# A change to a kernel

A Trainium2 kernel in raw Bass. Each change is traced through the code before it is run; then its result is given, and at the end why.

## The inputs

The reference program's inputs, by name, type and shape:

~~~text
x: float32 [2, 1024, 2048]
ctx_4096: float32 [2, 2048, 2048]
g_xattn: float32 [1]
g_ffn: float32 [1]
L0_xattn_x1_scale: float32 [1]
L0_xattn_x1_zp: float32 [1]
L0_xattn_x2_scale: float32 [1]
L0_xattn_x2_zp: float32 [1]
L0_ffn_U: float32 [2048, 512]
L0_ffn_S: float32 [512]
L0_ffn_V: float32 [2048, 512]
~~~

## The kernel

This version passes the check below. Parts that the changes do not touch are left out, as marked.

~~~python
import concourse.bass as bass
from concourse import mybir
from contextlib import ExitStack
def gated_block_program(nc, x, ctx_in, g_xattn, g_ffn, s1, z1, s2, z2, U, S, V, out):
    f32, bf16, f16, i32 = mybir.dt.float32, mybir.dt.bfloat16, mybir.dt.float16, mybir.dt.int32
    ALU, ACT, AX = mybir.AluOpType, mybir.ActivationFunctionType, mybir.AxisListType
    P = 128
    NB, SEQ, D = x.shape
    RANK = V.shape[1]
    KT = D // P
    RT = RANK // P
    W = 512
    NQ = D // W
    TB = SEQ // P
    NT = NB * TB
    CK = 2
    CQ = KT // CK
    CB = NQ * CQ
    NST = 4
    EPS = 1e-5
    MAGIC = 1.5 * 2.0 ** 23
    XS = 2.0 ** 9
    WS = 2.0 ** 14
    HS = 2.0 ** -15
# ... lines 25 to 27 left out
    V_k = V.rearrange("(k p) r -> p k r", p=P)
    U_o = U.rearrange("(o p) r -> p o r", p=P)
    es = ExitStack()
    with es:
        def sb(name, shape, dt):
            return es.enter_context(nc.sbuf_tensor(name, shape, dt))
        def sem(name):
            return es.enter_context(nc.semaphore(name))
# ... lines 36 to 41 left out
        xT_lo = sb("xT_lo", [P, KT, P], f16)
        piece = sb("piece", [P, 3, W], f32)
        qn = sb("qn", [P, 2, W], bf16)
        stage = sb("stage", [P, NST, CK, W], f32)
# ... lines 46 to 50 left out
        ones_f = sb("ones_f", [P, P], f32)
        ones_b = sb("ones_b", [P, P], bf16)
        par = sb("par", [P, 6], f32)
        s_col = sb("s_col", [P, RT], f32)
# ... lines 55 to 60 left out
        bvec = sb("bvec", [P, 2, 2], f32)
        ssq = sb("ssq", [P, 8 + 2 * NQ], f32)
        wsc = sb("wsc", [P, 1 + NQ, 5], f32)
        us_scale = sb("us_scale", [P, NQ, RT], f32)
        cy = sb("cy", [P, NQ], f32)
        def bank(name):
            return es.enter_context(nc.psum_tensor(name, [P, W], f32))
        acc = [bank("acc0"), bank("acc1")]
        hP = bank("hP")
        yP = [bank("y0"), bank("y1")]
        T = [bank("t0"), bank("t1"), bank("t2")]
        v_raw = u_hl[:, :, :, :, :].rearrange("p n r a w -> p (n r) (a w)").bitcast(f32)
        s_all = xT_hi[:, 0:2 * RT, :].rearrange("p k w -> p (k w)").bitcast(f32)
        junk = qn[:, :, :].rearrange("p a w -> p (a w)")
        (C_R1, C_R2, C_C1, C_C2, C_MC1, C_MC2, C_F1, C_F2, C_A, C_AF1, C_AF2, C_AFF, C_TG1, C_TG2,
         C_T0, C_SMAX, C_SMIN, C_TV) = [const[:, i:i + 1] for i in range(18)]
        P_S1, P_Z1, P_S2, P_Z2, P_G1, P_G2 = [par[:, i:i + 1] for i in range(6)]
        par_in = sem("par_in")
        x_in = sem("x_in")
        s_in = sem("s_in")
        stage_in = [sem(f"stage_in{i}") for i in range(NST)]
        v_in = sem("v_in")
        y_stored = sem("y_stored")
        setup_ready = sem("setup_ready")
        tanh_ready = sem("tanh_ready")
        const_step = sem("const_step")
        ctx_scaled = sem("ctx_scaled")
        ctx_round = sem("ctx_round")
# ... lines 89 to 102 left out
        t_read = sem("t_read")
# ... lines 104 to 113 left out
        sq_done = sem("sq_done")
        norm_sum = sem("norm_sum")
        norm_step = sem("norm_step")
# ... lines 117 to 120 left out
        def base(u):
            return 2 * NQ + (2 * NQ + 1) * u - (NQ if u == NT - 1 else 0)
        def x_piece(u, p):
            return base(u) + p
        def h_piece(u):
            return base(u) + NQ
        def q_piece(t, j):
            return NQ * t + j if t < 2 else base(t - 2) + NQ + 1 + j
        def s1_unit(t, n):
            b, m = t // TB, t % TB
            return NQ * TB * b + (2 * n + m if m < 2 else NQ * m + n)
        def stage_count(c):
            extra = (D // P // CK) // NST if c >= CB else 0
            return 16 * (c // NST + 1 + extra)
        NU = D // P // CK
        N_CONST = 16
        NORM_STEPS = 7
        def boundary_chunks(u):
            b, n = u // TB + 1, u % TB - (TB - 2)
            return list(range(CB * b + CQ * n, CB * b + CQ * (n + 1))) if b < NB and n >= 0 else []
        has_s1 = lambda u: u % TB not in (0, TB - 1)
        has_last = lambda u: u % TB != TB - 1
        def unit_bank(t, n):
            m = t % TB
            return (yP, acc)[n % 2][m] if m < 2 else acc[s1_unit(t, n) % 2]
        def colsum_bank(b, n):
            return acc[0] if b > 0 and n == 0 else hP
        xq = lambda t, n: ring[:, t % 3, n * W:(n + 1) * W]
        tiles_of = lambda b: (TB * b, TB * b + 1)
        block = es.enter_context(nc.Block())
        @block.gpsimd
        def _(pool):
            nc.gpsimd.memset(ident_f[:, :], 0.0)
            nc.gpsimd.memset(ident_b[:, :], 0.0)
            nc.gpsimd.memset(ones_f[:, :], 1.0)
            nc.gpsimd.memset(ones_b[:, :], 1.0).then_inc(setup_ready, 1)
            pool.wait_ge(setup_ready, 1)
            for m in (ident_f, ident_b):
                nc.gpsimd.affine_select(out=m[:, :], in_=m[:, :], compare_op=ALU.not_equal, fill=1.0,
                                        base=0, pattern=[[-1, P]], channel_multiplier=1)\
                    .then_inc(setup_ready, 1)
        @block.sync
        def _(sp):
            def load_x(t):
                if t >= 3:
                    sp.wait_ge(y_stored, 32 * (t - 2))
                if t >= 1:
                    sp.wait_ge(x_in, 16 * t)
                sp.dma_start(ring[:, t % 3, :], x_rows[t * P:(t + 1) * P, :]).then_inc(x_in, 16)
            def load_chunks(b, n, first=0, end=CQ):
                for i in range(first, end):
                    c = CB * b + CQ * n + i
                    if NST <= c < CB or c >= CB + NST:
                        sp.wait_ge(q2_ready, c - NST + 1)
                    elif c >= CB:
                        sp.wait_ge(ut_done, NQ * RT)
                    sp.dma_start(stage[:, c % NST, :, :],
                                 ctx_k[b, :, CK * i:CK * i + CK, n * W:(n + 1) * W])\
                        .then_inc(stage_in[c % NST], 16)
            for i, a in enumerate((s1, z1, s2, z2, g_xattn, g_ffn)):
                with nc.allow_non_contiguous_dma(reason="one scalar to all partitions"):
                    sp.dma_start(par[:, i:i + 1], a.rearrange("(o a) -> o a", o=1).to_broadcast([P, 1]))\
                        .then_inc(par_in, 16)
            with nc.allow_non_contiguous_dma(reason="512 scales"):
                sp.dma_start(s_col[:, :], S.rearrange("(r p) -> p r", p=P)).then_inc(par_in, 16)
            load_x(0)
            load_chunks(0, 0)
            load_x(1)
            load_chunks(0, 1)
            for i in range(4):
                sp.dma_start(v_raw[:, 4 * i:4 * i + 4, :], V_k[:, 4 * i:4 * i + 4, :]).then_inc(v_in, 16)
            sp.dma_start(s_all, S.rearrange("(o a) -> o a", o=1).to_broadcast([P, RANK])).then_inc(s_in, 16)
            load_chunks(0, 2)
            load_chunks(0, 3)
            load_x(2)
            for i in range(NU):
                if i < NST:
                    sp.wait_ge(q2_ready, CB - NST + i + 1)
                else:
                    sp.wait_ge(ut_done, RT * ((i - NST) // 2 + 1))
                sp.dma_start(stage[:, i % NST, :, :], U_o[:, CK * i:CK * i + CK, :])\
                    .then_inc(stage_in[i % NST], 16)
            for u in range(NT - 3):
                if u % TB == TB - 2:
# ... lines 205 to 212 left out
        def _(pe):
            def q_transpose(t, j):
                i = q_piece(t, j)
                pe.wait_ge(q_ready, NQ * t + j + 1)
                if i >= 3:
                    pe.wait_ge(t_read, i - 2)
                dst = T[i % 3][:, 0:W // 2].bitcast(bf16)
                for k in range(4):
                    mm = nc.tensor.transpose(dst[:, k * P:(k + 1) * P], qn[:, j % 2, k * P:(k + 1) * P], ident_b[:, :])
                mm.then_inc(t_written, 1)
            def f_transpose(i):
                pe.wait_ge(t_read, i - 2)
                for k in range(4):
                    mm = nc.tensor.transpose(T[i % 3][:, k * P:(k + 1) * P], piece[:, i % 3, k * P:(k + 1) * P],
                                             ident_f[:, :])
                mm.then_inc(t_written, 1)
            def x_transpose(u, p):
                pe.wait_ge(xs_ready, NQ * u + p + 1)
                f_transpose(x_piece(u, p))
            def colsum(b, n, k0=0, k1=KT):
                if k0 == 0 and b > 0 and n == 0:
                    pe.wait_ge(x1_ready, NQ * TB * b)
                if k0 == 0 and b > 0 and n == 1:
                    pe.wait_ge(h_evac, TB * b)
                if k0 == 0 and n > 0:
                    pe.wait_ge(corr_ready, NQ * b + n)
                for k in range(k0, k1):
                    if k % CK == 0:
                        pe.wait_ge(q2_ready, CB * b + CQ * n + k // CK + 1)
                    mm = nc.tensor.matmul(colsum_bank(b, n)[:, :], ones_b[:, :], q2[:, n, k, :],
                                          start=(k == 0), stop=(k == KT - 1))
                if k1 == KT:
                    mm.then_inc(colsum_done, 1)
            def s1_part(t, n, k0, k1):
                i, b, m = s1_unit(t, n), t // TB, t % TB
                if k0 == 0:
                    pe.wait_ge(t_read, q_piece(t, NQ - 1) + 1)
                    if m >= 2:
                        pe.wait_ge(x1_ready, i - 1)
                    elif n >= 2:
                        pe.wait_ge(x1_ready, s1_unit(t, n - 2) + 1)
                    elif b > 0 and n == 0:
                        pe.wait_ge(y_ready, NQ * TB * b)
                    elif b > 0:
                        pe.wait_ge(x1_ready, NQ * TB * b)
                        pe.wait_ge(corr_ready, NQ * b + 1)
                    if i == 8:
                        pe.wait_ge(split_lo, 2 * KT)
                for k in range(k0, k1):
                    mm = nc.tensor.matmul(unit_bank(t, n)[:, :], qT[:, t % 2, k, :], q2[:, n, k, :],
                                          start=(k == 0), stop=(k == KT - 1))
                if k1 == KT:
                    mm.then_inc(s1_done, 1)
            def mm3(u, k0=0, k1=KT):
                if k0 == 0:
                    pe.wait_ge(corr_ready, NQ * (u // TB + 1))
                    if u == 0:
                        pe.wait_ge(split_lo, KT)
                    else:
                        pe.wait_ge(h_evac, u)
                for k in range(k0, k1):
                    if k % 4 == 0:
                        pe.wait_ge(t_read, x_piece(u, k // 4) + 1)
                    nc.tensor.matmul(hP[:, :], xT_hi[:, k, :], v_hl[:, k, 0, :], start=(k == 0), stop=False)
                    nc.tensor.matmul(hP[:, :], xT_hi[:, k, :], v_hl[:, k, 1, :], start=False, stop=False)
                    mm = nc.tensor.matmul(hP[:, :], xT_lo[:, k, :], v_hl[:, k, 0, :], start=False, stop=(k == KT - 1))
                if k1 == KT:
                    mm.then_inc(mm3_done, 1)
            def mm4(u, n):
                i = NQ * u + n
                if n == 0:
                    pe.wait_ge(t_read, h_piece(u) + 1)
                if u % TB == 0 and n < 2:
                    pe.wait_ge(x1_ready, s1_unit(u + 1, 2) + 1)
                if u == 0:
                    pe.wait_ge(split_lo, KT + RT * NQ if n < 2 else KT + RT * (n + 1))
                if i >= 2:
                    pe.wait_ge(y_ready, i - 1)
                for r in range(RT):
                    nc.tensor.matmul(yP[i % 2][:, :], hT_hi[:, r, :], u_hl[:, n, r, 0, :], start=(r == 0), stop=False)
                    nc.tensor.matmul(yP[i % 2][:, :], hT_hi[:, r, :], u_hl[:, n, r, 1, :], start=False, stop=False)
                    mm = nc.tensor.matmul(yP[i % 2][:, :], hT_lo[:, r, :], u_hl[:, n, r, 0, :],
                                          start=False, stop=(r == RT - 1))
                mm.then_inc(y_done, 1)
            def pair(b):
                t0, t1 = tiles_of(b)
                if b == 0:
                    pe.wait_ge(setup_ready, 3)
                    for j in range(NQ):
                        q_transpose(t0, j)
                for n in range(NQ):
                    if b == 0 or n > 0:
                        colsum(b, n)
                    if b == 0 and n == 2:
                        pe.wait_ge(sq_done, 8)
                        nc.tensor.matmul(T[2][:, 0:8], ones_f[:, :], ssq[:, 0:8], start=True, stop=True)\
                            .then_inc(norm_sum, 1)
                    s1_part(t0, n, 0, KT)
                    if b == 0 and n == 0:
                        for j in range(NQ):
                            q_transpose(t1, j)
                    if n < NQ - 1:
                        s1_part(t1, n, 0, KT)
            def u_norm(n):
                pe.wait_ge(sq_done, 8 + 2 * n + 2)
                if n == 0:
                    pe.wait_ge(x1_ready, s1_unit(0, NQ - 1) + 1)
                    pe.wait_ge(x1_ready, s1_unit(1, 2) + 1)
                else:
                    pe.wait_ge(norm_step, NORM_STEPS * n + 1)
                nc.tensor.matmul(acc[0][:, 0:2], ones_f[:, :], ssq[:, 8 + 2 * n:10 + 2 * n], start=True, stop=True)\
                    .then_inc(norm_sum, 1)
            def u_transpose(n, rs):
                for r in rs:
                    q = RT * n + r
                    if q >= 2:
                        pe.wait_ge(split_lo, KT + q - 1)
                    for k in range(4):
                        i = 2 * n + k // 2
                        mm = nc.tensor.transpose(yP[q % 2][:, k * P:(k + 1) * P],
                                                 stage[:, i % NST, k % 2, r * P:(r + 1) * P], ident_f[:, :])
                    mm.then_inc(ut_done, 1)
            def stage2_block(u):
                t = u + 1
                if has_s1(u):
                    for n in range(NQ - 1):
                        s1_part(t, n, 0, KT)
                        x_transpose(u, n)
                    x_transpose(u, NQ - 1)
                else:
                    if u == 0:
                        pe.wait_ge(norm_step, 1)
                    for p in range(NQ):
                        x_transpose(u, p)
                if u == 0:
                    u_norm(0)
                    for n in range(NQ):
                        u_transpose(n, (0, 1))
                        mm3(u, 4 * n, 4 * n + 2)
                        if n + 1 < NQ:
                            u_norm(n + 1)
                        u_transpose(n, (2, 3))
                        mm3(u, 4 * n + 2, 4 * n + 4)
                else:
                    mm3(u)
                fill = None
                if has_last(u):
                    fill = lambda k0, k1: s1_part(t, NQ - 1, k0, k1)
                elif u + 1 < NT:
                    fill = lambda k0, k1: colsum(u // TB + 1, 0, k0, k1)
                if fill:
                    fill(0, KT // 2)
                pe.wait_ge(h_evac, u + 1)
                f_transpose(h_piece(u))
                if fill:
                    fill(KT // 2, KT)
                q = u + 2 < NT
                for n in range(NQ):
                    mm4(u, n)
                    if q and n < 2:
                        q_transpose(u + 2, n)
                    if q and n == 2:
                        q_transpose(u + 2, 2)
                        q_transpose(u + 2, 3)
# ... lines 377 to 381 left out
        def _(act):
            def chunks(cs):
                for c in cs:
                    act.wait_ge(stage_in[c % NST], stage_count(c))
                    a = stage[:, c % NST, :, :]
                    nc.scalar.activation(a, a, ACT.Relu, bias=P_Z2, scale=C_R2).then_inc(ctx_scaled, 1)
            def sqrt1(t):
                act.wait_ge(ln1_step, 6 * t + 2)
                nc.scalar.activation(ln1[:, 3:4], ln1[:, 2:3], ACT.Sqrt).then_inc(ln1_sqrt, 1)
            def sqrt2(u):
                act.wait_ge(ln2_step, 6 * u + 2)
                nc.scalar.activation(ln2[:, u % 2, 3:4], ln2[:, u % 2, 2:3], ACT.Sqrt).then_inc(ln2_sqrt, 1)
            def relu(t, j):
                i = q_piece(t, j)
                act.wait_ge(ln1_step, 6 * t + 6)
                if i >= 3:
                    act.wait_ge(t_written, i - 2)
                nc.scalar.activation(piece[:, i % 3, :], xq(t, j), ACT.Relu, bias=ln1[:, 6:7], scale=ln1[:, 5:6])\
                    .then_inc(q_relu, 1)
            def centre(t, j):
                i = q_piece(t, j)
                act.wait_ge(q_round, NQ * t + j + 1)
                if NQ * t + j >= 2:
                    ip = q_piece(t, j - 2) if j >= 2 else q_piece(t - 1, j + 2)
                    act.wait_ge(t_written, ip + 1)
                if t >= 2:
                    act.wait_ge(row_step, 2 * (t - 1))
                if t == 2 and j < 2:
                    act.wait_ge(sq_done, 8 + 2 * NQ)
                nc.scalar.activation(qn[:, j % 2, :], piece[:, i % 3, :], ACT.Identity, bias=C_MC1,
                                     accum_out=r1p[:, t % 2, j:j + 1]).then_inc(q_ready, 1)
            def hi(i, dst):
                act.wait_ge(t_written, i + 1)
                nc.scalar.activation(dst, T[i % 3][:, :], ACT.Copy).then_inc(t_hi, 1)
            def h_out(u):
                i = h_piece(u)
                act.wait_ge(mm3_done, u + 1)
                act.wait_ge(t_written, i - 2)
                nc.scalar.activation(piece[:, i % 3, :], hP[:, :], ACT.Copy, scale=HS).then_inc(h_evac, 1)
            def square(i, src):
                if i:
                    act.wait_ge(sq_done, i)
                nc.scalar.activation(junk, src.rearrange("p k w -> p (k w)"), ACT.Square, accum_out=ssq[:, i:i + 1])\
                    .then_inc(sq_done, 1)
            def norm_root(w):
                act.wait_ge(norm_step, NORM_STEPS * w + 1)
                nc.scalar.activation(wsc[:, w, 1:2], wsc[:, w, 0:1], ACT.Sqrt).then_inc(norm_sqrt, 1)
            def v_high(i):
                act.wait_ge(norm_step, NORM_STEPS)
                nc.scalar.activation(v_hl[:, i, 0, :], v_raw[:, i, :], ACT.Copy, scale=wsc[:, 0, 3:4])\
                    .then_inc(split_hi, 1)
            def u_squares(n):
                for i in (2 * n, 2 * n + 1):
                    act.wait_ge(stage_in[i % NST], 16 * (CB // NST + i // NST + 1))
                    square(8 + i, stage[:, i % NST, :, :])
            def u_high(n):
                act.wait_ge(norm_step, NORM_STEPS * (n + 2))
                for r in range(RT):
                    q = RT * n + r
                    act.wait_ge(split_lo, KT)
                    act.wait_ge(ut_done, q + 1)
                    nc.scalar.activation(u_hl[:, n, r, 0, :], yP[q % 2][:, :], ACT.Copy, scale=us_scale[:, n, r:r + 1])\
                        .then_inc(split_hi, 1)
            def pair(b):
                t0, t1 = tiles_of(b)
                if b == 0:
                    act.wait_ge(par_in, 16 * 7)
                    nc.scalar.activation(C_TG1, P_G1, ACT.Tanh).then_inc(tanh_ready, 1)
                    nc.scalar.activation(C_TG2, P_G2, ACT.Tanh).then_inc(tanh_ready, 1)
                    act.wait_ge(const_step, N_CONST)
                    quantise(t0, range(0, CQ))
                    quantise(t1, range(CQ, 2 * CQ))
                    act.wait_ge(v_in, 64)
                    act.wait_ge(t_written, q_piece(t1, NQ - 1) + 1)
                    for i in range(CQ):
                        chunks([2 * CQ + i])
                        square(i, v_raw[:, 2 * i:2 * i + 2, :])
                    chunks([3 * CQ, 3 * CQ + 1])
                    norm_root(0)
                    for i in range(2, CQ):
                        v_high(2 * i - 4)
                        v_high(2 * i - 3)
                        chunks([3 * CQ + i])
                    for i in range(2 * CQ - 4, KT):
                        v_high(i)
                else:
                    chunks(range(CB * b + 2 * CQ, CB * b + CB))
                sqrt2(t0)
            def quantise(t, cs):
                chunks(cs[0:2])
                sqrt1(t)
                chunks(cs[2:3])
                for j in range(3):
                    relu(t, j)
                chunks(cs[3:4])
                centre(t, 0)
                centre(t, 1)
                chunks(cs[4:5])
                relu(t, 3)
                centre(t, 2)
                chunks(cs[5:6])
                centre(t, 3)
                chunks(cs[6:8])
            def stage2_block(u):
                q, t = u + 2 < NT, u + 2
                for p in range(NQ):
                    hi(x_piece(u, p), xT_hi[:, 4 * p:4 * p + 4, :].rearrange("p k w -> p (k w)"))
                if u == 0:
                    u_squares(0)
                    norm_root(1)
                    for n in range(NQ):
                        if n + 1 < NQ:
                            u_squares(n + 1)
                        u_high(n)
                        if n + 1 < NQ:
                            norm_root(n + 2)
                if q:
                    sqrt1(t)
                chunks(boundary_chunks(u)[:5])
                h_out(u)
                hi(h_piece(u), hT_hi[:, :, :].rearrange("p k w -> p (k w)"))
                if q:
                    for j in range(3):
                        relu(t, j)
                    centre(t, 0)
                    centre(t, 1)
                if has_last(u):
                    sqrt2(u + 1)
                if q:
                    relu(t, 3)
                    centre(t, 2)
                    centre(t, 3)
                chunks(boundary_chunks(u)[5:])
                for hf in range(2):
                    act.wait_ge(y_ready, NQ * u + 2 * hf + 2)
                    act.dma_start(out_rows[u * P:(u + 1) * P, hf * D // 2:(hf + 1) * D // 2],
                                  ring[:, u % 3, hf * D // 2:(hf + 1) * D // 2]).then_inc(y_stored, 16)
            for b in range(NB):
                pair(b)
                for u in range(TB * b, TB * b + TB):
                    stage2_block(u)
            act.wait_ge(y_stored, 32 * NT)
        const_steps = [0]
        @block.vector
        def _(dve):
            ts, stt, tt = nc.vector.tensor_scalar, nc.vector.scalar_tensor_tensor, nc.vector.tensor_tensor
            def step(ins):
                const_steps[0] += 1
                ins.then_inc(const_step, 1)
                dve.wait_ge(const_step, const_steps[0])
            def constants():
                dve.wait_ge(par_in, 16 * 7)
                for s, r in ((P_S1, C_R1), (P_S2, C_R2)):
                    step(nc.vector.reciprocal(r, s))
                for z, c, mc, f in ((P_Z1, C_C1, C_MC1, C_F1), (P_Z2, C_C2, C_MC2, C_F2)):
                    step(ts(C_T0, z, 0.0, 255.0, ALU.max, ALU.min))
                    step(ts(mc, C_T0, MAGIC, None, ALU.add))
                    step(ts(c, mc, MAGIC, None, ALU.subtract))
                    step(tt(f, z, c, ALU.subtract))
                    step(ts(mc, mc, -1.0, None, ALU.mult))
                dve.wait_ge(tanh_ready, 2)
                step(stt(C_A, C_TG1, P_S1, P_S2, ALU.mult, ALU.mult))
                step(stt(C_AF1, C_A, -1.0, C_F1, ALU.mult, ALU.mult))
                step(stt(C_AF2, C_A, -1.0, C_F2, ALU.mult, ALU.mult))
                step(stt(C_AFF, C_AF1, -float(D), C_F2, ALU.mult, ALU.mult))
            def largest_s():
                dve.wait_ge(s_in, 16)
                step(nc.vector.tensor_reduce(C_SMAX, s_all, AX.X, ALU.max))
                step(nc.vector.tensor_reduce(C_SMIN, s_all, AX.X, ALU.min))
                step(stt(C_SMAX, C_SMIN, -1.0, C_SMAX, ALU.mult, ALU.max))
            def stats1(t):
                s = 6 * t
                dve.wait_ge(x_in, 16 * (t + 1))
                if t >= 1:
                    dve.wait_ge(q_relu, NQ * t)
                for n in range(NQ):
                    ins = nc.vector.bn_stats(st1[:, n, :], xq(t, n))
                ins.then_inc(ln1_step, 1)
                dve.wait_ge(ln1_step, s + 1)
                nc.vector.bn_aggr(ln1[:, 0:2], st1[:, :, :]).then_inc(ln1_agg, 1)
                dve.wait_ge(ln1_agg, t + 1)
                ts(ln1[:, 2:3], ln1[:, 1:2], EPS, None, ALU.add).then_inc(ln1_step, 1)
                dve.wait_ge(ln1_sqrt, t + 1)
                nc.vector.reciprocal(ln1[:, 4:5], ln1[:, 3:4]).then_inc(ln1_step, 1)
                dve.wait_ge(ln1_step, s + 3)
                stt(ln1[:, 7:8], ln1[:, 4:5], ln1[:, 2:3], ln1[:, 4:5], ALU.mult, ALU.mult).then_inc(ln1_step, 1)
                dve.wait_ge(ln1_step, s + 4)
                ts(ln1[:, 7:8], ln1[:, 7:8], -0.5, 1.5, ALU.mult, ALU.add).then_inc(ln1_agg2, 1)
                dve.wait_ge(ln1_agg2, 2 * t + 1)
                stt(ln1[:, 5:6], ln1[:, 4:5], C_R1, ln1[:, 7:8], ALU.mult, ALU.mult).then_inc(ln1_step, 1)
                dve.wait_ge(ln1_step, s + 5)
                stt(ln1[:, 7:8], ln1[:, 0:1], -1.0, ln1[:, 5:6], ALU.mult, ALU.mult).then_inc(ln1_agg2, 1)
                dve.wait_ge(ln1_agg2, 2 * t + 2)
                tt(ln1[:, 6:7], ln1[:, 7:8], P_Z1, ALU.add).then_inc(ln1_step, 1)
            def stats2(u):
                s, v = 6 * u, ln2[:, u % 2, :]
                dve.wait_ge(st2_ready, s1_unit(u, NQ - 1) + 1)
                nc.vector.bn_aggr(v[:, 0:2], st2[:, u % 2, :, :]).then_inc(ln2_step, 1)
                dve.wait_ge(ln2_step, s + 1)
                ts(v[:, 2:3], v[:, 1:2], EPS, None, ALU.add).then_inc(ln2_step, 1)
                dve.wait_ge(ln2_sqrt, u + 1)
                nc.vector.reciprocal(v[:, 4:5], v[:, 3:4]).then_inc(ln2_step, 1)
                dve.wait_ge(ln2_step, s + 3)
                stt(v[:, 7:8], v[:, 4:5], v[:, 2:3], v[:, 4:5], ALU.mult, ALU.mult).then_inc(ln2_step, 1)
                dve.wait_ge(ln2_step, s + 4)
                ts(v[:, 6:7], v[:, 7:8], -0.5, 1.5, ALU.mult, ALU.add).then_inc(ln2_step, 1)
                dve.wait_ge(ln2_step, s + 5)
                stt(v[:, 5:6], v[:, 4:5], XS, v[:, 6:7], ALU.mult, ALU.mult).then_inc(ln2_step, 1)
            def chunk(c):
                b, n, i = c // CB, c % CB // CQ, c % CQ
                a = stage[:, c % NST, :, :]
                dve.wait_ge(ctx_scaled, c + 1)
                ts(a, a, 255.0, MAGIC, ALU.min, ALU.add).then_inc(ctx_round, 1)
                dve.wait_ge(ctx_round, c + 1)
                if b > 0 and i == 0:
                    dve.wait_ge(s1_done, s1_unit(TB * b - 1, n) + 1)
                ts(q2[:, n, CK * i:CK * i + CK, :], a, C_MC2, None, ALU.add).then_inc(q2_ready, 1)
            def column_correction(b, n):
                dve.wait_ge(colsum_done, NQ * b + n + 1)
                ts(corr[:, n * W:(n + 1) * W], colsum_bank(b, n)[:, :], C_AF1, C_AFF, ALU.mult, ALU.add).then_inc(corr_ready, 1)
            def row_correction(t):
                dve.wait_ge(q_ready, NQ * (t + 1))
                nc.vector.tensor_reduce(bvec[:, t % 2, 0:1], r1p[:, t % 2, :], AX.X, ALU.add).then_inc(row_step, 1)
                dve.wait_ge(row_step, 2 * t + 1)
                tt(bvec[:, t % 2, 1:2], bvec[:, t % 2, 0:1], C_AF2, ALU.mult).then_inc(row_step, 1)
            def x1_unit(t, n):
                i = s1_unit(t, n)
                dve.wait_ge(row_step, 2 * t + 2)
                dve.wait_ge(q_relu, NQ * (t + 1))
                dve.wait_ge(corr_ready, NQ * (t // TB) + n + 1)
                stt(xq(t, n), xq(t, n), bvec[:, t % 2, 1:2], corr[:, n * W:(n + 1) * W], ALU.add, ALU.add)\
                    .then_inc(xc_ready, 1)
                dve.wait_ge(xc_ready, i + 1)
                dve.wait_ge(s1_done, i + 1)
                stt(xq(t, n), unit_bank(t, n)[:, :], C_A, xq(t, n), ALU.mult, ALU.add).then_inc(x1_ready, 1)
                dve.wait_ge(x1_ready, i + 1)
                nc.vector.bn_stats(st2[:, t % 2, n, :], xq(t, n)).then_inc(st2_ready, 1)
            def norm_piece(u, p):
                i = x_piece(u, p)
                if p == 0:
                    dve.wait_ge(ln2_step, 6 * u + 6)
                dve.wait_ge(t_written, i - 2)
                ts(piece[:, i % 3, :], xq(u, p), ln2[:, u % 2, 0:1], ln2[:, u % 2, 5:6], ALU.subtract, ALU.mult)\
                    .then_inc(xs_ready, 1)
            def lo(u, p):
                if p < NQ:
                    i, k = x_piece(u, p), slice(4 * p, 4 * p + 4)
                    h, l = xT_hi[:, k, :], xT_lo[:, k, :]
                else:
                    i, h, l = h_piece(u), hT_hi[:, :, :], hT_lo[:, :, :]
                flat = lambda a: a.rearrange("p k w -> p (k w)")
                dve.wait_ge(t_hi, 5 * u + p + 1)
                tt(flat(l), T[i % 3][:, :], flat(h), ALU.subtract).then_inc(t_read, 1)
            def round_piece(t, j):
                i = q_piece(t, j)
                dve.wait_ge(q_relu, NQ * t + j + 1)
                ts(piece[:, i % 3, :], piece[:, i % 3, :], 255.0, MAGIC, ALU.min, ALU.add).then_inc(q_round, 1)
            def qT_piece(t, j):
                i = q_piece(t, j)
                dve.wait_ge(t_written, i + 1)
                nc.vector.tensor_copy(qT[:, t % 2, 4 * j:4 * j + 4, :].rearrange("p k w -> p (k w)"),
                                      T[i % 3][:, 0:W // 2].bitcast(bf16)).then_inc(t_read, 1)
            def y_unit(u, n):
                i = NQ * u + n
                dve.wait_ge(y_done, i + 1)
                stt(xq(u, n), yP[i % 2][:, :], cy[:, n:n + 1], xq(u, n), ALU.mult, ALU.add).then_inc(y_ready, 1)
            def quantise(t, cs):
                stats1(t)
                chunk(cs[0])
                if t > 0:
                    column_correction(0, 0)
                chunk(cs[1])
                chunk(cs[2])
                for j in range(3):
                    round_piece(t, j)
                chunk(cs[3])
                qT_piece(t, 0)
                chunk(cs[4])
                round_piece(t, 3)
                qT_piece(t, 1)
                qT_piece(t, 2)
                chunk(cs[5])
                qT_piece(t, 3)
                row_correction(t)
                chunk(cs[6])
                chunk(cs[7])
            def pair(b):
                t0, t1 = tiles_of(b)
                if b == 0:
                    quantise(t0, range(0, CQ))
                    quantise(t1, range(CQ, 2 * CQ))
                ahead = 1 if b == 0 else 2
                for n in range(NQ):
                    for i in range(CQ):
                        if b == 0 and n == 1 and i == 4:
                            largest_s()
                        if b == 0 and n == 2 and i == 2:
                            v_norm()
                        if b == 0 and n == 2 and i >= 2:
                            v_low(2 * i - 4)
                            v_low(2 * i - 3)
                        if n + ahead < NQ and (b, n) != (0, 0):
                            chunk(CB * b + CQ * (n + ahead) + i)
                        if i == 1 and n > 0:
                            column_correction(b, n)
                    if b == 0 and n == 2:
                        for i in range(2 * CQ - 4, KT):
                            v_low(i)
                    x1_unit(t0, n)
                    if n < NQ - 1:
                        x1_unit(t1, n)
                stats2(t0)
            def norm(w, sums, factor):
                s, v = NORM_STEPS * w, wsc[:, w, :]
                dve.wait_ge(norm_sum, w + 1)
                nc.vector.tensor_reduce(v[:, 0:1], sums, AX.X, ALU.add).then_inc(norm_step, 1)
                dve.wait_ge(norm_sqrt, w + 1)
                ts(v[:, 1:2], v[:, 1:2], factor, 1e-30, ALU.mult, ALU.max).then_inc(norm_step, 1)
                dve.wait_ge(norm_step, s + 2)
                ts(v[:, 2:3].bitcast(i32), v[:, 1:2].bitcast(i32), 0x7F800000, None, ALU.bitwise_and)\
                    .then_inc(norm_step, 1)
                dve.wait_ge(norm_step, s + 3)
                nc.vector.reciprocal(v[:, 3:4], v[:, 2:3]).then_inc(norm_step, 1)
                dve.wait_ge(norm_step, s + 4)
                ts(v[:, 3:4], v[:, 3:4], WS, None, ALU.mult).then_inc(norm_step, 1)
                dve.wait_ge(norm_step, s + 5)
            def v_norm():
                norm(0, T[2][:, 0:8], 1.0)
                ts(C_TV, wsc[:, 0, 2:3], 1.0 / (XS * HS * WS * WS), None, ALU.mult).then_inc(norm_step, 1)
                dve.wait_ge(norm_step, NORM_STEPS - 1)
                tt(C_TV, C_TV, C_TG2, ALU.mult).then_inc(norm_step, 1)
                dve.wait_ge(norm_step, NORM_STEPS)
            def v_low(i):
                dve.wait_ge(split_hi, i + 1)
                stt(v_hl[:, i, 1, :], v_raw[:, i, :], wsc[:, 0, 3:4], v_hl[:, i, 0, :], ALU.mult, ALU.subtract)\
                    .then_inc(split_lo, 1)
            def u_norm(n):
                w = n + 1
                norm(w, acc[0][:, 0:2], C_SMAX)
                tt(cy[:, n:n + 1], wsc[:, w, 2:3], C_TV, ALU.mult).then_inc(norm_step, 1)
                ts(us_scale[:, n, :], s_col[:, :], wsc[:, w, 3:4], None, ALU.mult).then_inc(norm_step, 1)
                dve.wait_ge(norm_step, NORM_STEPS * (w + 1))
            def u_low(n):
                for r in range(RT):
                    q = RT * n + r
                    dve.wait_ge(split_hi, KT + q + 1)
                    stt(u_hl[:, n, r, 1, :], yP[q % 2][:, :], us_scale[:, n, r:r + 1], u_hl[:, n, r, 0, :],
                        ALU.mult, ALU.subtract).then_inc(split_lo, 1)
            def stage2_block(u):
                q, t = u + 2 < NT, u + 2
                cs = boundary_chunks(u)
                if u % TB == 0:
                    for p in range(3):
                        norm_piece(u, p)
                for p in range(NQ):
                    if has_s1(u) and p < 3:
                        x1_unit(u + 1, p)
                    lo(u, p)
                    if p == 0:
                        norm_piece(u, 3)
                if u == 0:
                    u_norm(0)
                    for n in range(NQ):
                        u_low(n)
                        if n + 1 < NQ:
                            u_norm(n + 1)
                if q:
                    stats1(t)
                for c in cs[:5]:
                    chunk(c)
                lo(u, NQ)
                if q:
                    for j in range(3):
                        round_piece(t, j)
                if has_last(u):
                    x1_unit(u + 1, NQ - 1)
                    stats2(u + 1)
                elif u + 1 < NT:
                    column_correction(u // TB + 1, 0)
                for n in range(NQ):
                    if n == NQ - 1 and (u + 1) % TB:
                        for p in range(3):
                            norm_piece(u + 1, p)
                    y_unit(u, n)
                    if q and n < 2:
                        qT_piece(t, n)
                    if q and n == 0:
                        round_piece(t, 3)
                    if q and n == 2:
                        qT_piece(t, 2)
                        qT_piece(t, 3)
                    for c in cs[5 + n:6 + n]:
                        chunk(c)
                if q:
                    row_correction(t)
            constants()
            for b in range(NB):
                pair(b)
                for u in range(TB * b, TB * b + TB):
                    stage2_block(u)
_INS = ['x', 'ctx_4096', 'g_xattn', 'g_ffn', 'L0_xattn_x1_scale', 'L0_xattn_x1_zp', 'L0_xattn_x2_scale',
        'L0_xattn_x2_zp', 'L0_ffn_U', 'L0_ffn_S', 'L0_ffn_V']
_OUTS = [((2, 1024, 2048), 'float32')]
def kernel(**inputs):
# ... lines 786 to 791 left out
    for name in _INS:
        a = _np.ascontiguousarray(inputs[name])
        arrays[f"in_{name}_dram"] = a
        args.append(nc.dram_tensor(f"in_{name}_dram", a.shape, _mybir.dt.from_np(a.dtype), kind="ExternalInput").ap())
    for i, (shape, dtype) in enumerate(_OUTS):
        dt = _mybir.dt.from_np(_np.dtype(dtype))
        args.append(nc.dram_tensor(f"out_{i}_dram", shape, dt, kind="ExternalOutput").ap())
# ... lines 799 to 802 left out
~~~

## The check

Each version is built for the chip and then run in the instruction-level simulator with its race detector on. The run must end, and the outputs must be finite and agree with the reference within bounds. A version can fail by a data race, a semaphore race, a deadlock, NaN or inf, wrong values, a read of memory that it has not written, or a refusal by the build. The simulator fills memory that was never written with NaN and refuses most reads of bytes that still belong to an earlier tile.

## Change 1, to the kernel above

~~~diff
--- before.py
+++ after.py
@@ -71,7 +71,8 @@
         T = [bank("t0"), bank("t1"), bank("t2")]
         v_raw = u_hl[:, :, :, :, :].rearrange("p n r a w -> p (n r) (a w)").bitcast(f32)
         s_all = xT_hi[:, 0:2 * RT, :].rearrange("p k w -> p (k w)").bitcast(f32)
-        junk = qn[:, :, :].rearrange("p a w -> p (a w)")
+        junk_v = xT_lo[:, 0:8, :].rearrange("p k w -> p (k w)").bitcast(bf16)
+        junk_u = qn[:, :, :].rearrange("p a w -> p (a w)")
         (C_R1, C_R2, C_C1, C_C2, C_MC1, C_MC2, C_F1, C_F2, C_A, C_AF1, C_AF2, C_AFF, C_TG1, C_TG2,
          C_T0, C_SMAX, C_SMIN, C_TV) = [const[:, i:i + 1] for i in range(18)]
         P_S1, P_Z1, P_S2, P_Z2, P_G1, P_G2 = [par[:, i:i + 1] for i in range(6)]
@@ -79,7 +80,7 @@
         x_in = sem("x_in")
         s_in = sem("s_in")
         stage_in = [sem(f"stage_in{i}") for i in range(NST)]
-        v_in = sem("v_in")
+        v_in = [sem(f"v_in{i}") for i in range(4)]
         y_stored = sem("y_stored")
         setup_ready = sem("setup_ready")
         tanh_ready = sem("tanh_ready")
@@ -134,6 +135,7 @@
             return 16 * (c // NST + 1 + extra)
         NU = D // P // CK
         N_CONST = 16
+        N_FIRST = 2
         NORM_STEPS = 7
         def boundary_chunks(u):
             b, n = u // TB + 1, u % TB - (TB - 2)
@@ -177,18 +179,12 @@
                     sp.dma_start(stage[:, c % NST, :, :],
                                  ctx_k[b, :, CK * i:CK * i + CK, n * W:(n + 1) * W])\
                         .then_inc(stage_in[c % NST], 16)
-            for i, a in enumerate((s1, z1, s2, z2, g_xattn, g_ffn)):
-                with nc.allow_non_contiguous_dma(reason="one scalar to all partitions"):
-                    sp.dma_start(par[:, i:i + 1], a.rearrange("(o a) -> o a", o=1).to_broadcast([P, 1]))\
-                        .then_inc(par_in, 16)
-            with nc.allow_non_contiguous_dma(reason="512 scales"):
-                sp.dma_start(s_col[:, :], S.rearrange("(r p) -> p r", p=P)).then_inc(par_in, 16)
             load_x(0)
             load_chunks(0, 0)
             load_x(1)
-            load_chunks(0, 1)
             for i in range(4):
-                sp.dma_start(v_raw[:, 4 * i:4 * i + 4, :], V_k[:, 4 * i:4 * i + 4, :]).then_inc(v_in, 16)
+                load_chunks(0, 1, 2 * i, 2 * i + 2)
+                sp.dma_start(v_raw[:, 4 * i:4 * i + 4, :], V_k[:, 4 * i:4 * i + 4, :]).then_inc(v_in[i], 16)
             sp.dma_start(s_all, S.rearrange("(o a) -> o a", o=1).to_broadcast([P, RANK])).then_inc(s_in, 16)
             load_chunks(0, 2)
             load_chunks(0, 3)
@@ -303,24 +299,25 @@
                 for n in range(NQ):
                     if b == 0 or n > 0:
                         colsum(b, n)
-                    if b == 0 and n == 2:
-                        pe.wait_ge(sq_done, 8)
-                        nc.tensor.matmul(T[2][:, 0:8], ones_f[:, :], ssq[:, 0:8], start=True, stop=True)\
-                            .then_inc(norm_sum, 1)
                     s1_part(t0, n, 0, KT)
                     if b == 0 and n == 0:
                         for j in range(NQ):
                             q_transpose(t1, j)
                     if n < NQ - 1:
                         s1_part(t1, n, 0, KT)
+                    if b == 0 and n == 0:
+                        pe.wait_ge(sq_done, 8)
+                        pe.wait_ge(t_read, q_piece(t1, NQ - 1) + 1)
+                        nc.tensor.matmul(T[2][:, 0:8], ones_f[:, :], ssq[:, 0:8], start=True, stop=True)\
+                            .then_inc(norm_sum, 1)
             def u_norm(n):
                 pe.wait_ge(sq_done, 8 + 2 * n + 2)
                 if n == 0:
                     pe.wait_ge(x1_ready, s1_unit(0, NQ - 1) + 1)
                     pe.wait_ge(x1_ready, s1_unit(1, 2) + 1)
-                else:
+                if n >= 2:
                     pe.wait_ge(norm_step, NORM_STEPS * n + 1)
-                nc.tensor.matmul(acc[0][:, 0:2], ones_f[:, :], ssq[:, 8 + 2 * n:10 + 2 * n], start=True, stop=True)\
+                nc.tensor.matmul(acc[0][:, 2 * n:2 * n + 2], ones_f[:, :], ssq[:, 8 + 2 * n:10 + 2 * n], start=True, stop=True)\
                     .then_inc(norm_sum, 1)
             def u_transpose(n, rs):
                 for r in rs:
@@ -346,12 +343,13 @@
                         x_transpose(u, p)
                 if u == 0:
                     u_norm(0)
+                    u_norm(1)
                     for n in range(NQ):
                         u_transpose(n, (0, 1))
                         mm3(u, 4 * n, 4 * n + 2)
-                        if n + 1 < NQ:
+                        u_transpose(n, (2, 3))
+                        if 1 <= n < NQ - 1:
                             u_norm(n + 1)
-                        u_transpose(n, (2, 3))
                         mm3(u, 4 * n + 2, 4 * n + 4)
                 else:
                     mm3(u)
@@ -418,7 +416,7 @@
                 act.wait_ge(mm3_done, u + 1)
                 act.wait_ge(t_written, i - 2)
                 nc.scalar.activation(piece[:, i % 3, :], hP[:, :], ACT.Copy, scale=HS).then_inc(h_evac, 1)
-            def square(i, src):
+            def square(i, src, junk):
                 if i:
                     act.wait_ge(sq_done, i)
                 nc.scalar.activation(junk, src.rearrange("p k w -> p (k w)"), ACT.Square, accum_out=ssq[:, i:i + 1])\
@@ -433,10 +431,13 @@
             def u_squares(n):
                 for i in (2 * n, 2 * n + 1):
                     act.wait_ge(stage_in[i % NST], 16 * (CB // NST + i // NST + 1))
-                    square(8 + i, stage[:, i % NST, :, :])
-            def u_high(n):
+                    square(8 + i, stage[:, i % NST, :, :], junk_u)
+            def v_squares(i):
+                act.wait_ge(v_in[i // 2], 16)
+                square(i, v_raw[:, 2 * i:2 * i + 2, :], junk_v)
+            def u_high(n, rs):
                 act.wait_ge(norm_step, NORM_STEPS * (n + 2))
-                for r in range(RT):
+                for r in rs:
                     q = RT * n + r
                     act.wait_ge(split_lo, KT)
                     act.wait_ge(ut_done, q + 1)
@@ -445,25 +446,28 @@
             def pair(b):
                 t0, t1 = tiles_of(b)
                 if b == 0:
+                    for i, a in enumerate((s1, z1, s2, z2, g_xattn, g_ffn)):
+                        with nc.allow_non_contiguous_dma(reason="one scalar to all partitions"):
+                            act.dma_start(par[:, i:i + 1], a.rearrange("(o a) -> o a", o=1).to_broadcast([P, 1]))\
+                                .then_inc(par_in, 16)
+                    with nc.allow_non_contiguous_dma(reason="512 scales"):
+                        act.dma_start(s_col[:, :], S.rearrange("(r p) -> p r", p=P)).then_inc(par_in, 16)
                     act.wait_ge(par_in, 16 * 7)
                     nc.scalar.activation(C_TG1, P_G1, ACT.Tanh).then_inc(tanh_ready, 1)
                     nc.scalar.activation(C_TG2, P_G2, ACT.Tanh).then_inc(tanh_ready, 1)
-                    act.wait_ge(const_step, N_CONST)
+                    act.wait_ge(const_step, N_FIRST)
                     quantise(t0, range(0, CQ))
                     quantise(t1, range(CQ, 2 * CQ))
-                    act.wait_ge(v_in, 64)
+                    chunks([2 * CQ, 2 * CQ + 1])
+                    norm_root(0)
+                    for i in range(2 * CQ + 2, CB):
+                        v_high(i - 2 * CQ - 2)
+                        chunks([i])
+                    for i in range(KT - 2, KT):
+                        v_high(i)
                     act.wait_ge(t_written, q_piece(t1, NQ - 1) + 1)
-                    for i in range(CQ):
-                        chunks([2 * CQ + i])
-                        square(i, v_raw[:, 2 * i:2 * i + 2, :])
-                    chunks([3 * CQ, 3 * CQ + 1])
-                    norm_root(0)
-                    for i in range(2, CQ):
-                        v_high(2 * i - 4)
-                        v_high(2 * i - 3)
-                        chunks([3 * CQ + i])
-                    for i in range(2 * CQ - 4, KT):
-                        v_high(i)
+                    u_squares(0)
+                    u_squares(1)
                 else:
                     chunks(range(CB * b + 2 * CQ, CB * b + CB))
                 sqrt2(t0)
@@ -474,26 +478,39 @@
                 for j in range(3):
                     relu(t, j)
                 chunks(cs[3:4])
+                if t == 0:
+                    act.wait_ge(const_step, N_CONST)
                 centre(t, 0)
                 centre(t, 1)
                 chunks(cs[4:5])
                 relu(t, 3)
                 centre(t, 2)
+                if t > 0:
+                    v_squares(0)
+                    v_squares(1)
                 chunks(cs[5:6])
                 centre(t, 3)
-                chunks(cs[6:8])
+                if t > 0:
+                    v_squares(2)
+                    v_squares(3)
+                for i in (6, 7):
+                    chunks(cs[i:i + 1])
+                    if t > 0:
+                        v_squares(2 * i - 8)
+                        v_squares(2 * i - 7)
             def stage2_block(u):
                 q, t = u + 2 < NT, u + 2
                 for p in range(NQ):
                     hi(x_piece(u, p), xT_hi[:, 4 * p:4 * p + 4, :].rearrange("p k w -> p (k w)"))
                 if u == 0:
-                    u_squares(0)
                     norm_root(1)
+                    norm_root(2)
                     for n in range(NQ):
-                        if n + 1 < NQ:
+                        u_high(n, (0, 1))
+                        if 1 <= n < NQ - 1:
                             u_squares(n + 1)
-                        u_high(n)
-                        if n + 1 < NQ:
+                        u_high(n, (2, 3))
+                        if 1 <= n < NQ - 1:
                             norm_root(n + 2)
                 if q:
                     sqrt1(t)
@@ -529,11 +546,12 @@
                 const_steps[0] += 1
                 ins.then_inc(const_step, 1)
                 dve.wait_ge(const_step, const_steps[0])
-            def constants():
+            def first_constants():
                 dve.wait_ge(par_in, 16 * 7)
                 for s, r in ((P_S1, C_R1), (P_S2, C_R2)):
                     step(nc.vector.reciprocal(r, s))
-                for z, c, mc, f in ((P_Z1, C_C1, C_MC1, C_F1), (P_Z2, C_C2, C_MC2, C_F2)):
+            def constants():
+                for z, c, mc, f in ((P_Z2, C_C2, C_MC2, C_F2), (P_Z1, C_C1, C_MC1, C_F1)):
                     step(ts(C_T0, z, 0.0, 255.0, ALU.max, ALU.min))
                     step(ts(mc, C_T0, MAGIC, None, ALU.add))
                     step(ts(c, mc, MAGIC, None, ALU.subtract))
@@ -549,7 +567,7 @@
                 step(nc.vector.tensor_reduce(C_SMAX, s_all, AX.X, ALU.max))
                 step(nc.vector.tensor_reduce(C_SMIN, s_all, AX.X, ALU.min))
                 step(stt(C_SMAX, C_SMIN, -1.0, C_SMAX, ALU.mult, ALU.max))
-            def stats1(t):
+            def stats1_sums(t):
                 s = 6 * t
                 dve.wait_ge(x_in, 16 * (t + 1))
                 if t >= 1:
@@ -561,6 +579,12 @@
                 nc.vector.bn_aggr(ln1[:, 0:2], st1[:, :, :]).then_inc(ln1_agg, 1)
                 dve.wait_ge(ln1_agg, t + 1)
                 ts(ln1[:, 2:3], ln1[:, 1:2], EPS, None, ALU.add).then_inc(ln1_step, 1)
+            def stats1(t):
+                s = 6 * t
+                if t > 0:
+                    stats1_sums(t)
+                else:
+                    constants()
                 dve.wait_ge(ln1_sqrt, t + 1)
                 nc.vector.reciprocal(ln1[:, 4:5], ln1[:, 3:4]).then_inc(ln1_step, 1)
                 dve.wait_ge(ln1_step, s + 3)
@@ -673,27 +697,26 @@
                 ahead = 1 if b == 0 else 2
                 for n in range(NQ):
                     for i in range(CQ):
-                        if b == 0 and n == 1 and i == 4:
+                        if b == 0 and n == 0 and i == 0:
                             largest_s()
-                        if b == 0 and n == 2 and i == 2:
+                        if b == 0 and n == 1 and i == 2:
                             v_norm()
-                        if b == 0 and n == 2 and i >= 2:
-                            v_low(2 * i - 4)
-                            v_low(2 * i - 3)
+                        if b == 0 and (n == 1 and i >= 2 or n == 2):
+                            v_low(CQ * (n - 1) + i - 2)
                         if n + ahead < NQ and (b, n) != (0, 0):
                             chunk(CB * b + CQ * (n + ahead) + i)
                         if i == 1 and n > 0:
                             column_correction(b, n)
                     if b == 0 and n == 2:
-                        for i in range(2 * CQ - 4, KT):
-                            v_low(i)
+                        v_low(KT - 2)
+                        v_low(KT - 1)
                     x1_unit(t0, n)
                     if n < NQ - 1:
                         x1_unit(t1, n)
                 stats2(t0)
             def norm(w, sums, factor):
                 s, v = NORM_STEPS * w, wsc[:, w, :]
-                dve.wait_ge(norm_sum, w + 1)
+                dve.wait_ge(norm_sum, 3 if w == 1 else w + 1)
                 nc.vector.tensor_reduce(v[:, 0:1], sums, AX.X, ALU.add).then_inc(norm_step, 1)
                 dve.wait_ge(norm_sqrt, w + 1)
                 ts(v[:, 1:2], v[:, 1:2], factor, 1e-30, ALU.mult, ALU.max).then_inc(norm_step, 1)
@@ -717,7 +740,7 @@
                     .then_inc(split_lo, 1)
             def u_norm(n):
                 w = n + 1
-                norm(w, acc[0][:, 0:2], C_SMAX)
+                norm(w, acc[0][:, 2 * n:2 * n + 2], C_SMAX)
                 tt(cy[:, n:n + 1], wsc[:, w, 2:3], C_TV, ALU.mult).then_inc(norm_step, 1)
                 ts(us_scale[:, n, :], s_col[:, :], wsc[:, w, 3:4], None, ALU.mult).then_inc(norm_step, 1)
                 dve.wait_ge(norm_step, NORM_STEPS * (w + 1))
@@ -741,9 +764,10 @@
                         norm_piece(u, 3)
                 if u == 0:
                     u_norm(0)
+                    u_norm(1)
                     for n in range(NQ):
                         u_low(n)
-                        if n + 1 < NQ:
+                        if 1 <= n < NQ - 1:
                             u_norm(n + 1)
                 if q:
                     stats1(t)
@@ -774,7 +798,8 @@
                         chunk(c)
                 if q:
                     row_correction(t)
-            constants()
+            stats1_sums(0)
+            first_constants()
             for b in range(NB):
                 pair(b)
                 for u in range(TB * b, TB * b + TB):
~~~

### Trace

1. Hunks, in order. With D=2048, RANK=512: KT=16, RT=4, NQ=4, TB=8, CQ=8, CB=32, NST=4, NU=8.
- `junk` splits into `junk_v` (on `xT_lo[:, 0:8, :]`, bitcast bf16) and `junk_u` (on `qn`).
- `v_in` becomes four semaphores; `N_FIRST = 2`.
- SP: the `par`/`s_col` DMAs leave; V quarters interleave with chunks 8..15.
- PE: the V-norm matmul into `T[2]` moves to the end of n=0; `u_norm` writes `acc[0][:, 2n:2n+2]` and waits on `norm_step` only for n>=2; `u_norm(0)` and `u_norm(1)` are issued together.
- ACT: `v_squares`, `u_high(n, rs)`, parameter DMAs on ACT, `const_step` waits split, `v_high` interleaved with chunks, `u_squares(0)`, `u_squares(1)` move into `pair(0)`, `norm_root(1)`, `norm_root(2)` back to back.
- DVE: `first_constants`, `stats1_sums`, `constants()` inside `stats1(0)`; `largest_s`, `v_norm`, `v_low` earlier; `norm_sum` wait of 3 for w=1; `u_norm(0)`, `u_norm(1)` together.

2. `junk_v` shape. Eight slices of 128 f16 give 1024 two-byte elements; the source is 2 x 512 f32 = 1024 elements. The counts match, and SBUF is a legal ACT destination. `xT_lo` is next written in `lo(0, p)`, after `t_hi`, which ACT raises long after the squares, themselves chained by `act.wait_ge(sq_done, i)`.

3. Constants. `first_constants` gives `const_step` 1, 2 (C_R1, C_R2), so `N_FIRST` covers C_R2 in `chunks`; P_Z2 is covered by `act.wait_ge(par_in, 16 * 7)`, the full count. `constants()` adds 5+5+4 = 14, total 16 = `N_CONST`, waited on before `centre(0, 0)` reads C_MC1. DVE order: `stats1_sums(0)`, `first_constants`, `constants()`, then `ln1_sqrt`. ACT: two chunks, then `sqrt1(0)` on `ln1_step >= 2`, already raised. `chunk` reads C_MC2 after `stats1(0)`. No cycle here.

4. V load and squares. SP order: chunks 8, 9, V0, 10, 11, V1, 12, 13, V2, 14, 15, V3. Chunk c waits `q2_ready >= c - 3`. In `quantise(t1)` ACT runs `v_squares(0), (1)` after chunk 12 (`v_in[0]`), `(2), (3)` after chunk 13 (`v_in[1]`), `(4), (5)` after chunk 14 (V2, issued before 14), `(6), (7)` after chunk 15 (V3, issued straight after 15 with no wait). Rows 2i..2i+1 lie in quarter i//2. Each semaphore carries one DMA. Closed.

5. V norm in `T[2]`. `q_piece(1, 3)` = 7; `pe.wait_ge(t_read, 8)` covers the read of piece 5 in `T[2]`. PE reaches it after `s1_part(1, 0)`, needing only chunks 0..7, tile 1's `qT` and `sq_done` 8. DVE `v_norm()` sits at n=1, i=2, after chunks 16, 17 and `column_correction(0, 1)`; `colsum(0, 1)` follows the norm matmul on PE and needs chunks 8..15 and `corr_ready` 1. ACT runs chunks 16, 17, then `norm_root(0)`. These line up. The next write of `T[2]`, x piece 8, waits `norm_step >= 1`.

6. `v_high`/`v_low`. ACT: `v_high(i - 18)` then chunk i, i=18..31, giving 0..13, then 14, 15. DVE: n=1, i=2..7 gives `v_low` 0..5 before chunks 18..23; n=2, i=0..7 gives 6..13 before chunks 24..31; then 14, 15. Sixteen each, in lockstep. `v_raw[:, i]` lies over `v_hl`'s neighbour `u_hl`, guarded by `act.wait_ge(split_lo, KT)` in `u_high`.

7. Early `u_squares(0), (1)`. U chunks i=0..3 need `q2_ready >= 29..32` and `load_x(2)`, which waits only on `x_in`. `stage_in` wait is 16*(8+0+1) = 144: eight context chunks plus one. `junk_u` overlays `qn`, guarded by `act.wait_ge(t_written, 8)`. `sq_done` reaches 12, then `sqrt2(0)`. DVE needs nothing from ACT between chunk 31 and `stats2(0)`'s `ln2_sqrt`.

8. `acc[0]` between PE and DVE. `u_norm(0)` waits `x1_ready` 7 and 6: unit 6 is tile 0, n=3, bank `acc[0]`, so its read is over. PE writes columns 0:2 and 2:4, `norm_sum` 2 and 3; DVE waits for 3 before either read. PE `u_norm(2)` waits `norm_step >= 15`: V gives 1..7, w=1 gives 8..14, the w=2 reduce is 15, so both reads are done. `u_norm(3)` waits 22, the w=3 reduce. Do later users of `acc[0]` clash? The fill `s1_part(1, 3)` uses `acc[1]`. The bank is never shared in time.

9. `norm_root` pair. `norm_root(1)` waits `norm_step >= 8`, raises `norm_sqrt` 2; `norm_root(2)` waits 15, which DVE reaches with only `norm_sqrt >= 2` and `norm_sum >= 3`. Then `norm_sqrt` 3 and `norm_step` 21. No cycle.

10. U loop, n=0. PE `u_transpose(0, (0, 1))` (q=0, 1), `mm3`, then q=2 waits `split_lo >= 17`, i.e. `u_low` q=0, needing `split_hi` 17 from `u_high(0, (0, 1))`, which waits `norm_step >= 14`. All proceed; `ut_done` reaches 4.

11. n=1: can `u_squares(2)` be met? ACT order: `u_high(1, (0, 1))`, `u_squares(2)`, `u_high(1, (2, 3))`. `u_squares(2)` needs U chunks i=4, 5; SP waits `ut_done >= 4 * ((i - 4)//2 + 1)` = 4 for both, already reached. `stage_in` wait 160 matches. These overwrite slots 0, 1, whose ACT squares (8, 9) completed before PE's `sq_done >= 10` wait, ahead of the transposes. PE q=6 waits `split_lo >= 21` (q=4 low), q=7 waits 22 (q=5 low); both follow `u_high(1, (0, 1))`. PE `u_norm(2)` needs `sq_done` 14, given. DVE `u_low(1)` finishes after `u_high(1, (2, 3))`, then `u_norm(2)` needs `norm_sum` 4 and `norm_root(3)` at `norm_step >= 22`. Consistent.

12. n=2 and n=3. `u_high(2)` waits 28, the end of w=3. `u_squares(3)` needs i=6, 7 at `ut_done >= 8`; slots 2, 3 were squared before `sq_done >= 12` in PE `u_norm(1)`. q=8 waits `split_lo` 23, met. `norm_root(4)` waits 29; `u_high(3)` waits 35 = 7*5. `sq_done` ends at 16, matching `centre`'s `8 + 2 * NQ`.

13. `largest_s` and `s_all`. It now runs at n=0, i=0, after `quantise(t1)`; the S DMA follows V3 on SP with no wait. `xT_hi` is written by `hi` after `t_written`, downstream of DVE's `norm_piece`, and `step` waited for the reduce. `s_col` read in DVE `u_norm` is covered by `dve.wait_ge(par_in, 112)`. `const_step` values 17..19 come after both ACT waits by the DVE's own chain.

14. `v_raw` reads in `v_high` rest on the `v_in[i]` waits passed earlier on ACT; DVE `v_low` inherits them through `split_hi`. `ssq[:, 8:12]` writes precede PE reads by `sq_done`. `junk_u` from `u_squares(2)` follows square 11 through the `sq_done` chain. `mm4` and `kernel` are partly left out; nothing is inferred from them.

15. Weighing. No cycle, count mismatch or unguarded access was found. The riskiest new access is the pair of `acc[0]` writes against the DVE reduces, closed by `dve.wait_ge(norm_sum, 3 if w == 1 else w + 1)` and `pe.wait_ge(norm_step, NORM_STEPS * n + 1)`; next is `T[2]`, closed by the added `t_read` wait. The forecast is a pass.

Verdict before the run: it passes the check (chance of passing: 80 in 100).

### Result

The version passed the check.

## Why change 1 passed

A near version failed with a data race:

~~~text
PsumBankConflict: PSUM bank conflict (core 0): DVE READ(acc0) and the earlier PE WRITE(acc0) both use PSUM bank 0, partitions 0-31, and nothing orders them: the earlier instruction is PE instruction #227 and engine DVE is only synchronized with PE instructions through #226.
Prior Instruction I-556 :  PE Matmult wait:S[sq_done]>=12 out=[dt.float32@acc0_set+2:[[512, 128], [1, 2]]] in=[dt.float32@ssq_set+10:[[16, 128], [1, 2]], dt.float32@ones_f_set:[[128, 128], [1, 128]]] start_tensor_calc=True stop_tensor_calc=True tile_size=(128, 128) tile_position=(0, 0)  update:S[norm_sum]++1
[cut]
~~~

From that version to this one:

~~~diff
--- before.py
+++ after.py
@@ -316,4 +316,6 @@
                     pe.wait_ge(x1_ready, s1_unit(0, NQ - 1) + 1)
                     pe.wait_ge(x1_ready, s1_unit(1, 2) + 1)
+                if n >= 2:
+                    pe.wait_ge(norm_step, NORM_STEPS * n + 1)
                 nc.tensor.matmul(acc[0][:, 2 * n:2 * n + 2], ones_f[:, :], ssq[:, 8 + 2 * n:10 + 2 * n], start=True, stop=True)\
                     .then_inc(norm_sum, 1)
@@ -715,5 +717,5 @@
             def norm(w, sums, factor):
                 s, v = NORM_STEPS * w, wsc[:, w, :]
-                dve.wait_ge(norm_sum, w + 1)
+                dve.wait_ge(norm_sum, 3 if w == 1 else w + 1)
                 nc.vector.tensor_reduce(v[:, 0:1], sums, AX.X, ALU.add).then_inc(norm_step, 1)
                 dve.wait_ge(norm_sqrt, w + 1)
~~~

The change gives each U norm its own columns, `acc[0][:, 2 * n:2 * n + 2]`, and issues PE `u_norm(0)` and `u_norm(1)` back to back. Disjoint columns do not separate two engines. The Trainium skill, page "PSUM — Partial Sum Buffer", states that a different address in the same bank and quadrant still collides, and the message applies the same rule.

The near version waited `norm_sum >= w + 1`, which is 2 for w=1: the V norm plus `u_norm(0)`. The message names the unordered write: `wait:S[sq_done]>=12`, `acc0_set+2`, `ssq_set+10`, which is `u_norm(1)`, since 8 + 2 + 2 = 12. The DVE is synchronized through #226 only, so the reader is likely the w=1 `tensor_reduce` of columns 0:2.

`dve.wait_ge(norm_sum, 3 if w == 1 else w + 1)` holds that reduce until both matmuls have completed. `pe.wait_ge(norm_step, NORM_STEPS * n + 1)` for n >= 2 closes the opposite direction: 15 is the w=2 reduce and 22 the w=3 reduce, so each later matmul follows the last read of the bank. A version lacking only that wait is not run. In the kernel before the change, the `else` branch made every matmul after the first wait for the previous reduce, so `w + 1` sufficed there.

On a chip. No chip run of this version is shown, and a pass in the simulator leaves that open.

The trace in hindsight. Step 8 decided it: it treated `acc[0]` as one bank, found the `norm_sum` wait of 3 and recounted 15 and 22 correctly; step 15 named both lines.

Step 7 is false at "DVE needs nothing from ACT between chunk 31 and `stats2(0)`'s `ln2_sqrt`": `v_low(14)` and `v_low(15)` follow chunk 31 and wait `split_hi` 15 and 16. ACT issues those `v_high` calls ahead of `u_squares(0)`, so no cycle arises.

Step 14 is false in calling `mm4` partly left out: its whole body is printed, and the omitted PE lines come after `stage2_block`. Nothing in the verdict rests on it.

Step 6's "`v_hl`'s neighbour `u_hl`" rests on left-out allocation lines; the overlay of `v_raw` on `u_hl` is printed. The run settles the absence of deadlock and reported races in the simulator only.

To carry over. When small matmuls are batched into disjoint columns of one PSUM bank, check that the first DVE read waits for the last matmul of the batch and that each later matmul waits for the last read. The guard goes by bank and quadrant, not by column.
